# A change to a kernel

A Trainium2 kernel in raw Bass. Each change is traced through the code before it is run; then its result is given, and at the end why.

## The inputs

From the reference program:

~~~python
kernel_name = 'mk_xattn_ffn_d1_seqx_r8_d8a6bd'
~~~

The reference program's inputs, by name, type and shape:

~~~text
x: float32 [4, 512, 128]
ctx_1024: float32 [4, 154, 128]
mask_SxS2_ik0: int32 [512, 154]
L0_xattn_Wq: float32 [128, 128]
L0_xattn_bq: float32 [128]
L0_xattn_Wk: float32 [128, 128]
L0_xattn_bk: float32 [128]
L0_xattn_Wv: float32 [128, 128]
L0_xattn_bv: float32 [128]
L0_xattn_Wo: float32 [128, 128]
L0_xattn_bo: float32 [128]
L0_ffn_Wg: float32 [128, 16]
L0_ffn_W1: float32 [16, 128, 256]
L0_ffn_b1: float32 [16, 256]
L0_ffn_W11: float32 [16, 128, 256]
L0_ffn_b11: float32 [16, 256]
L0_ffn_W2: float32 [16, 256, 128]
L0_ffn_b2: float32 [16, 128]
L0_ffn_Ws1: float32 [128, 512]
L0_ffn_bs1: float32 [512]
L0_ffn_Ws11: float32 [128, 512]
L0_ffn_bs11: float32 [512]
L0_ffn_Ws2: float32 [512, 128]
L0_ffn_bs2: float32 [128]
~~~

## The kernel

This version passes the check below. Parts that the changes do not touch are left out, as marked.

~~~python
from contextlib import ExitStack
import concourse.bass as bass
from concourse import mybir
ALU = mybir.AluOpType
ACT = mybir.ActivationFunctionType
AX = mybir.AxisListType
F32 = mybir.dt.float32
F32R = mybir.dt.float32r
BF16 = mybir.dt.bfloat16
I32 = mybir.dt.int32
U32 = mybir.dt.uint32
P = 128
B, S, D = 4, 512, 128
NH, DK = 16, 8
SK = 154
SKP = 160
NG, HG = 4, 4
NE, H = 16, 256
NX = 18
NT = B * S // P
QT = S // P
TOK = B * S
EPS = 1e-5
MASKED = -float(2 ** 100)
BIG = 1e30
TILES = 2 * TOK // P + NE
SLOTS = TILES * P
RUN = TILES - 1
GROUPS = (0, 4, 5, 1, 6, 7, 2, 8, 9, 3, 10, 11)
FILL = 8
XW = D + 2
C_ID = 0
C_MQ = 128
C_MK = 129
C_SELM = 130
C_SELO = 134
C_EPS = 138
C_DESC = 139
C_UP = 155
C_T128 = 283
C_TILE = C_T128 + NE
C_SPARE = C_TILE + TILES
C_DEST = C_SPARE + TILES
C_QUAD = C_DEST + 2 * NT
C_ROW = C_QUAD + HG
C_FIRST = C_ROW + 1
C_LAST = C_FIRST + 1
C_END = C_LAST + 32
V_BQ, V_BK, V_B1, V_B11 = 0, 4, 8, 12
V_END = 16
CW = SKP + P
WE = 2 * H + 2 * D
WB = 2 * H + 4
WU = WB + D
RP = 5
RW = 8
RH = 3
RF = 8
class Chain:
    def __init__(self, eng, sem):
        self.eng, self.sem, self.base, self.i, self.per, self.k = eng, sem, 0, 0, 0, 0
    def then(self, ins):
        self.k += 1
        ins.then_inc(self.sem, 1)
        self.eng.wait_ge(self.sem, self.i * self.per + (self.base + self.k))
    def enter(self, i, per, first):
        self.base, self.i, self.per, self.k = self.base + self.k - first * per, i, per, 0
    def leave(self, end):
        assert self.k == self.per, (self.k, self.per)
        self.base, self.i, self.per, self.k = self.base + end * self.per, 0, 0, 0
def reach(eng, sem, i, per, k):
    if isinstance(i, int) and i * per + k <= 0:
        return
    eng.wait_ge(sem, i * per + k)
def first_of(i):
    return isinstance(i, int) and i == 0
def block_of(n):
    return 4 * GROUPS[n // 4] + n % 4
def rung(n):
    return sum(block_of(i) >= NE for i in range(n))
def build(nc, x, ctx_t, wq, wk, wv, wo, mask_q, mask_k, bias_cols, bv_rows, bo_rows, bs_rows, wg,
          w_shared, w_up, w_down, consts, out):
    stack = ExitStack()
    with stack:
        def sb(name, shape, dt=F32):
            return stack.enter_context(nc.sbuf_tensor(name, shape, dt))
        def sem(name):
            return stack.enter_context(nc.semaphore(name))
        slot_dram = nc.dram_tensor("slot_rows", (SLOTS, XW), F32, kind="Internal").ap()
        result_dram = nc.dram_tensor("result_rows", (SLOTS + 2 * TOK, D), F32, kind="Internal").ap()
        w_dram = nc.dram_tensor("w_biased", (NE, P, WU), F32, kind="Internal").ap()
        cst = sb("cst", [P, C_END])
        vec = sb("vec", [P, V_END])
        xs = sb("xs", [P, NT, D])
        x_hi, x_lo = sb("x_hi", [P, TOK], F32R), sb("x_lo", [P, TOK], F32R)
        bn, mv = sb("bn", [P, NT, 6]), sb("mv", [P, NT, 2])
        std, rstd, nmr = sb("std", [P, NT]), sb("rstd", [P, NT]), sb("nmr", [P, NT])
        xr = [sb(f"xr{k}", [P, NT, XW]) for k in range(2)]
        lg, top, one1, one2, scr2 = (sb(n, [P, NT, NE]) for n in ("lg", "top", "one1", "one2", "scr2"))
        m1, m2, mi, g1, g2, ex = (sb(n, [P, NT]) for n in ("m1", "m2", "mi", "g1", "g2", "ex"))
        sel = sb("sel", [P, NT, NE], BF16)
        cum, nb, thr = (sb(n, [P, B + 1, NE]) for n in ("cum", "nb", "thr"))
        end, delta, q_new, q_jump = (sb(n, [P, B, NE]) for n in ("end", "delta", "q_new", "q_jump"))
        q_last, q_step = sb("q_last", [P, B + 1, NE]), sb("q_step", [P, NE])
        rank, piece = sb("rank", [P, QT, NE]), sb("piece", [P, QT, NE])
        scr, past = sb("scr", [P, NE, NE]), sb("past", [P, B, NE])
        te_part, te_one, te_col = sb("te_part", [P, B]), sb("te_one", [P, B + 1]), sb("te_col", [P, 1])
        slot_f, slot = sb("slot_f", [P, 2, NT]), sb("slot", [P, 2, NT], U32)
        on_t = sb("on_t", [P, S])
        xn_b = on_t[:, :].rearrange("p (q d) -> p q d", q=QT)
        zero = sb("zero", [P, FILL * XW])
        table_in = sb("table_in", [P, 1])
        bsr = sb("bsr", [P, D])
        wg_s, wg_hl = sb("wg_s", [P, NE]), sb("wg_hl", [P, 2 * NE], F32R)
        w_raw = sb("w_raw", [P, 2, WE])
        up_b, one_b = sb("up_b", [P, P], BF16), sb("one_b", [P, P], BF16)
        w = sb("w", [P, 2, 2, 2 * H], F32R)
        wd = sb("wd", [P, NE, 2 * D])
        wr = sb("wr", [P, NE, WU])
        y_b = sb("y_b", [P, 2, D])
        attention = ExitStack()
        def sa(name, shape, dt=F32):
            return attention.enter_context(nc.sbuf_tensor(name, shape, dt))
        bor, row_nan = sa("bor", [P, D]), sa("row_nan", [P, QT])
        row_any, row_inv = sa("row_any", [P, QT]), sa("row_inv", [P, QT])
        wo_s, bvr, ctx_s = sa("wo_s", [P, D]), sa("bvr", [P, D]), sa("ctx_s", [P, B, CW])
        identb = sa("identb", [P, P], BF16)
        mq_b, mk_b = sa("mq_b", [P, QT, SK], BF16), sa("mk_b", [P, S], BF16)
        wq_hi, wq_lo = sa("wq_hi", [P, NG * P], F32R), sa("wq_lo", [P, NG * P], F32R)
        wk_hi, wk_lo = sa("wk_hi", [P, NG * P], F32R), sa("wk_lo", [P, NG * P], F32R)
        wv_hi, wv_lo = sa("wv_hi", [P, D], F32R), sa("wv_lo", [P, D], F32R)
        mbq, mbk = sa("mbq", [P, NG]), sa("mbk", [P, NG])
        mpad = sa("mpad", [P, 2, QT, P])
        vx, vl = sa("vx", [P, NH, 32]), sa("vl", [P, NG, HG, 32])
        c_hi, c_lo = sa("c_hi", [P, CW], F32R), sa("c_lo", [P, CW], F32R)
        k_part, k_stack = sa("k_part", [P, 2, SKP], F32R), sa("k_stack", [P, 2, SKP])
        ks, ksl = sa("ks", [P, NH, SKP], F32R), sa("ksl", [P, NG, HG, 32], F32R)
        v_all = sa("v_all", [P, 2, D])
        q_part, qs = sa("q_part", [P, 2, S], F32R), sa("qs", [P, NG, S], F32R)
        setup = ExitStack()
        def ss(name, shape, dt=F32):
            return setup.enter_context(nc.sbuf_tensor(name, shape, dt))
        wq_raw, wk_raw, wv_raw = ss("wq_raw", [P, NG * P]), ss("wk_raw", [P, NG * P]), ss("wv_raw", [P, D])
        mq_raw, mk_raw = ss("mq_raw", [P, QT, SK], I32), ss("mk_raw", [P, S], I32)
        setup.close()
        pf = sa("pf", [P, RP, S])
        o_s = sa("o_s", [P, S])
        rinv = sa("rinv", [P, QT, HG])
        on = sa("on", [P, QT, D])
        attention.close()
        te = sb("te", [1, TILES], I32)
        xg = sb("xg", [P, 2, 4, XW])
        wu = sb("wu", [P, RW, WU])
        x_t = sb("x_t", [P, 2, 4 * P])
        gate, dest = sb("gate", [P, TILES]), sb("dest", [P, TILES], U32)
        e_s, e_h = sb("e_s", [P, 2, H]), sb("e_h", [P, RH, H])
        yo = sb("yo", [P, 4, D])
        xo = sb("xo", [P, NT, 2, D])
        f_s, f_h = sb("f_s", [P, 2, S]), sb("f_h", [P, RF, S])
        ps = stack.enter_context(nc.psum_tensor("ps", [P, 8, 512], F32))
        Q_, M_, KS_, ST_, O_, T_ = 0, 1, 2, 4, 6, 7
        AB_, SUM_ = 2, (0, 6)
        TX_, A_, B_, Y_ = 0, 2, 4, 6
        (ld_x, ld_c, ld_w, ld_m, ld_ctx, ld_b, zeroed, dve_step, cleared, scanned, consts_done, whi_done, ln_var, ln_std, ln_step, normed, turned_mm, turned_hi, turned_lo, lgt_mm,
         xn_done, xt_done, xhi_done, xlo_done, ctx_hi_done, ctx_split, k_mm,
         k_part_done, k_stack_done, ks_done, ksl_done, v_mm, v_done, rinv_done, vx_done, vl_done, q_mm,
         q_part_done, qs_done, smax_mm, max_done, mt_mm, qmax_done, st_mm, exp_done, pv_mm, os_done, ot_mm,
         on_done, ont_mm, ont_done, x1_mm, x1_done, w_split, lg_done, ex_in, ex_done, copied, sel_done,
         rank_mm, rank_read, slots_done, sent, tile_known, te_summed, te_mm, a_mm, b_mm, silu_done, h_done, w2_mm,
         x2_done, tx_mm, xgt_done, meta_done, gate_mm, lin_mm, esilu_done, eh_done,
         ey_mm, yo_done, out_done, stored, ld_wk, ld_wq, ld_xr, ld_cr, ld_wr, pool_cleared, bias_done, wlo_done, scaled, wk_split, biased, w_kept, y_summed, ld_d) = (sem(n) for n in (
            "ld_x ld_c ld_w ld_m ld_ctx ld_b zeroed dve_step cleared scanned "
            "consts_done whi_done ln_var ln_std ln_step normed turned_mm turned_hi turned_lo lgt_mm "
            "xn_done xt_done xhi_done xlo_done ctx_hi_done ctx_split k_mm k_part_done "
            "k_stack_done ks_done ksl_done v_mm v_done rinv_done vx_done vl_done q_mm q_part_done qs_done smax_mm "
            "max_done mt_mm qmax_done st_mm exp_done pv_mm os_done ot_mm on_done ont_mm ont_done x1_mm x1_done "
            "w_split lg_done ex_in ex_done copied sel_done rank_mm rank_read slots_done sent tile_known te_summed te_mm a_mm b_mm "
            "silu_done h_done w2_mm x2_done tx_mm xgt_done meta_done "
            "gate_mm lin_mm esilu_done eh_done ey_mm yo_done out_done stored ld_wk ld_wq ld_xr ld_cr ld_wr pool_cleared bias_done wlo_done scaled wk_split biased w_kept y_summed ld_d").split())
        ld_f = [sem(f"ld_f{par}") for par in range(2)]
        ld_g = [sem(f"ld_g{par}") for par in range(2)]
        ld_u = [sem(f"ld_u{r}") for r in range(RW)]
        ld_r = [sem(f"ld_r{c}") for c in range(B)]
        returned = [sem(f"returned{r}") for r in range(4)]
        ident = cst[:, C_ID:C_ID + P]
        def up_weights(n):
            e = block_of(n)
            return wr[:, e, :] if e < NE else wu[:, rung(n) % RW, :]
        block = stack.enter_context(nc.Block())
        @block.sync
        def _(sp):
            sp.dma_start(xs[:, 0:QT, :], x[:, 0:QT, :]).then_inc(ld_x, 16)
            sp.dma_start(cst[:, :], consts).then_inc(ld_c, 16)
            sp.dma_start(wk_raw[:, :], wk).then_inc(ld_wk, 16)
            sp.dma_start(wq_raw[:, :], wq).then_inc(ld_wq, 16)
            sp.dma_start(vec[:, :], bias_cols).then_inc(ld_c, 16)
            sp.dma_start(ctx_s[:, 0:1, :], ctx_t[:, 0:1, :]).then_inc(ld_ctx, 16)
            sp.dma_start(mq_raw[:, :, :], mask_q).then_inc(ld_m, 16)
            sp.dma_start(mk_raw[:, :], mask_k).then_inc(ld_m, 16)
            for dst, src in ((wv_raw, wv), (bvr, bv_rows), (wg_s, wg)):
                sp.dma_start(dst[:, :], src).then_inc(ld_w, 16)
            sp.dma_start(xs[:, QT:NT, :], x[:, QT:NT, :]).then_inc(ld_xr, 16)
            sp.dma_start(ctx_s[:, 1:B, :], ctx_t[:, 1:B, :]).then_inc(ld_cr, 16)
            for dst, src in ((bor, bo_rows), (wo_s, wo)):
                sp.dma_start(dst[:, :], src).then_inc(ld_wr, 16)
            for e in range(2):
                sp.dma_start(w_raw[:, e, :], w_shared[e, :, :]).then_inc(ld_f[e], 16)
            sp.dma_start(bsr[:, :], bs_rows).then_inc(ld_b, 16)
            sp.dma_start(wd[:, :, :], w_down.rearrange("e p n -> p e n")).then_inc(ld_d, 16)
            sp.dma_start(wr[:, :, :], w_up.rearrange("e p n -> p e n")).then_inc(ld_d, 16)
            sp.wait_ge(pool_cleared, 1)
            sp.dma_start(slot_dram.rearrange("(p a s) n -> p a (s n)", p=P, s=FILL),
                         zero[:, :].unsqueeze(1).to_broadcast([P, TILES // FILL, FILL * XW])).then_inc(zeroed, 16)
            rows = slot_dram.rearrange("(g j p) n -> g p j n", p=P, j=4)
            def load_rows(g):
                if g >= 2:
                    sp.wait_ge(tx_mm, g - 1)
                    sp.wait_ge(meta_done, g - 1)
                sp.dma_start(xg[:, g % 2, :, :], rows[GROUPS[g]]).then_inc(ld_g[g % 2], 16)
            ring = [n for n in range(RUN) if block_of(n) >= NE]
            def load_weights(d):
                n = block_of(ring[d])
                e = sp.value_load(te[0:1, n:n + 1], min_val=0, max_val=NE - 1)
                if d >= RW:
                    sp.wait_ge(yo_done, ring[d - RW] + 1)
                sp.dma_start(wu[:, d % RW, :], w_dram[bass.ds(e, 1), :, :].rearrange("a p n -> (a p) n")
                             ).then_inc(ld_u[d % RW], 16)
# ... lines 228 to 236 left out
            d = RW
            for n in range(RUN):
                if n % 4 == 1 and n // 4 + 3 < TILES // 4:
                    load_rows(n // 4 + 3)
# ... lines 241 to 243 left out
            for r in range(4):
                sp.wait_ge(returned[r], (RUN - r + 3) // 4 * 16)
            pairs = result_dram[SLOTS:SLOTS + 2 * TOK, :].rearrange("(p t k) d -> p t k d", t=NT, k=2)
            for c in range(B):
# ... lines 248 to 254 left out
        def _(dve):
            chain = Chain(dve, dve_step)
            link = chain.then
            def statistics(tiles, rows):
                for t, row in zip(tiles, rows):
                    last = dve.bn_stats(bn[:, t, :], row)
                return last
            def block_statistics(c):
                tiles = range(QT * c, QT * c + QT)
                link(statistics(tiles, (xs[:, t, :] for t in tiles)))
                for t in tiles:
                    last = dve.bn_aggr(mv[:, t, :], bn[:, t, :])
                return last
            def scales(count, cols):
                dve.wait_ge(ln_std, count)
                link(dve.reciprocal(rstd[:, cols], std[:, cols]))
                dve.scalar_tensor_tensor(out=nmr[:, cols], in0=mv[:, cols, 0], scalar=-1.0, in1=rstd[:, cols],
                                         op0=ALU.mult, op1=ALU.mult).then_inc(scaled, 1)
            def norm_block(c):
                for t in range(QT):
                    last = dve.tensor_scalar(xn_b[:, t, :], xs[:, t, :], rstd[:, t:t + 1], nmr[:, t:t + 1],
                                             ALU.mult, ALU.add)
                last.then_inc(xn_done, 1)
            def batch_rows(b, nb, q):
                return xs[:, bass.ds((b + nb) * QT + q, 1), :].rearrange("p a d -> p (a d)")
            def batch_statistics(b, nb):
                reach(dve, x1_done, b, 1, nb + 1)
                statistics(range(QT), (batch_rows(b, nb, q) for q in range(QT))).then_inc(ln_step, 1)
                reach(dve, ln_step, b, 3, 3 * nb + 1)
                for q in range(QT):
                    last = dve.bn_aggr(mv[:, q, :], bn[:, q, :])
                last.then_inc(ln_var, 1)
# ... lines 287 to 299 left out
            def batch_low(b, nb):
                reach(dve, turned_hi, b, 1, nb + 1)
                tok = bass.ds((b + nb) * S, S)
                dve.tensor_tensor(x_lo[:, tok], ps[:, T_, :], x_hi[:, tok].bitcast(F32), ALU.subtract).then_inc(turned_lo, 1)
            def four(v, b):
                return v[:, QT * b:QT * b + QT]
            def four_rows(v, b):
                return four(v, b).unsqueeze(2).to_broadcast([P, QT, NE])
            desc = cst[:, C_DESC:C_DESC + NE].unsqueeze(1).to_broadcast([P, QT, NE])
            def largest(b, of, m, one):
                tiles = slice(QT * b, QT * b + QT)
                link(dve.tensor_reduce(four(m, b), of[:, tiles, :], AX.X, ALU.max))
                link(dve.tensor_tensor(one[:, tiles, :], of[:, tiles, :], four_rows(m, b), ALU.is_equal))
            def first_of_largest(b, one):
                tiles = slice(QT * b, QT * b + QT)
                link(dve.tensor_tensor(one[:, tiles, :], one[:, tiles, :], desc, ALU.mult))
                link(dve.tensor_reduce(four(mi, b), one[:, tiles, :], AX.X, ALU.max))
                link(dve.tensor_tensor(one[:, tiles, :], four_rows(mi, b), desc, ALU.is_equal))
            def read_logits(b):
                tiles = slice(QT * b, QT * b + QT)
                dve.wait_ge(lgt_mm, b + 1)
                parts = ps[:, M_, 0:2 * QT * NE].rearrange("p (t a e) -> p t a e", a=2, e=NE)
                link(dve.tensor_copy(lg[:, tiles, :], parts[:, :, 0, :]))
                dve.tensor_tensor(lg[:, tiles, :], parts[:, :, 1, :], lg[:, tiles, :], ALU.add).then_inc(lg_done, 1)
# ... lines 324 to 339 left out
            def gates(b):
                dve.wait_ge(ex_done, b + 1)
                link(dve.tensor_scalar(four(g2, b), four(ex, b), 1.0, None, ALU.add))
                link(dve.reciprocal(four(g1, b), four(g2, b)))
                tiles = slice(QT * b, QT * b + QT)
                dve.tensor_copy(xr[0][:, tiles, D:D + 1], four(g1, b).unsqueeze(2))
                dve.tensor_tensor(xr[1][:, tiles, D:D + 1], four(g1, b).unsqueeze(2), four(ex, b).unsqueeze(2), ALU.mult)
            def per_row(v):
                return v.unsqueeze(1).to_broadcast([P, QT, NE])
            def slots(b, step):
                tiles = slice(QT * b, QT * b + QT)
# ... lines 351 to 379 left out
            def next_blocks(b):
                dve.tensor_scalar(thr[:, b + 1, :], nb[:, b + 1, :], float(P), None, ALU.mult)
                link(dve.scalar_tensor_tensor(out=q_step[:, :], in0=delta[:, b, :], scalar=0.0, in1=q_jump[:, b, :],
                                              op0=ALU.is_gt, op1=ALU.mult))
                link(dve.tensor_tensor(q_last[:, b + 1, :], q_last[:, b, :], q_step[:, :], ALU.add))
            def tile_experts():
                link(dve.tensor_scalar(past[:, :, :], end[:, :, :], cst[:, C_ROW:C_ROW + 1], None, ALU.is_le))
                link(dve.tensor_reduce(te_part[:, :], past[:, :, :], AX.X, ALU.add))
                link(dve.scalar_tensor_tensor(out=te_one[:, 0:B], in0=past[:, :, NE - 1], scalar=-float(NE), in1=te_part[:, :],
                                              op0=ALU.mult, op1=ALU.add))
                dve.tensor_reduce(te_col[:, :], te_one[:, :], AX.X, ALU.add).then_inc(te_summed, 1)
            def low_block(c):
                dve.wait_ge(xhi_done, c + 1)
                dve.tensor_tensor(x_lo[:, c * S:(c + 1) * S], ps[:, T_, :],
                                  x_hi[:, c * S:(c + 1) * S].bitcast(F32), ALU.subtract).then_inc(xlo_done, 1)
            dve.memset(mpad[:, :, :, :], 0.0)
            for v, first in ((cum, 0), (nb, 1), (thr, P)):
                dve.memset(v[:, 0, :], float(first))
            dve.wait_ge(ld_x, 16)
            block_statistics(0).then_inc(ln_var, 1)
# ... lines 400 to 421 left out
            def other_lows():
                dve.wait_ge(whi_done, 4)
                for hi, lo, raw in ((wv_hi[:, :], wv_lo[:, :], wv_raw[:, :]),
                                    (wg_hl[:, 0:NE], wg_hl[:, NE:2 * NE], wg_s[:, :])):
                    last = dve.tensor_tensor(lo, raw, hi.bitcast(F32), ALU.subtract)
                last.then_inc(wlo_done, 1)
# ... lines 428 to 434 left out
            def empty_rows():
                link(dve.tensor_reduce(row_nan[:, :], mq_b[:, :, :], AX.X, ALU.max))
                link(dve.tensor_scalar(row_any[:, :], row_nan[:, :], 0.0, None, ALU.is_equal))
                link(dve.reciprocal(row_inv[:, :], row_any[:, :]))
                link(dve.tensor_tensor(row_nan[:, :], row_any[:, :], row_inv[:, :], ALU.mult))
                link(dve.tensor_scalar(row_nan[:, :], row_nan[:, :], -1.0, None, ALU.add))
            def add_bias(q):
                rows = xs[:, :, :].rearrange("p (b q) d -> p b q d", q=QT)[:, :, q, :]
                return dve.scalar_tensor_tensor(out=rows, in0=rows, scalar=row_nan[:, q:q + 1],
                                                in1=bor[:, :].unsqueeze(1).to_broadcast([P, B, D]),
                                                op0=ALU.add, op1=ALU.add)
            def key_stack(b, m):
                reach(dve, k_part_done, b, 4, m + 1)
                reach(dve, ks_done, b, 16, 4 * m - 4)
                dve.scalar_tensor_tensor(out=k_stack[:, m % 2, :], in0=ps[:, Q_, 0:SKP],
                                         scalar=vec[:, V_BK + m % 4:V_BK + m % 4 + 1], in1=k_part[:, m % 2, :].bitcast(F32),
                                         op0=ALU.add, op1=ALU.subtract).then_inc(k_stack_done, 1)
            def q_stack(b, m):
                reach(dve, q_part_done, b, 4, m + 1)
                reach(dve, st_mm, b, 20, 5 * m + 5 - 20)
                dve.scalar_tensor_tensor(out=qs[:, m % 4, :], in0=ps[:, Q_, :],
                                         scalar=vec[:, V_BQ + m % 4:V_BQ + m % 4 + 1], in1=q_part[:, m % 2, :].bitcast(F32),
                                         op0=ALU.add, op1=ALU.subtract).then_inc(qs_done, 1)
            def row_max(b, m, q):
                for a in range(2):
                    reach(dve, smax_mm, b, 32, 8 * m + 2 * q + a + 1)
                    dve.tensor_reduce(mpad[:, m % 2, q, 96 + 2 * a:98 + 2 * a],
                                      ps[:, KS_ + a, 0:2 * SK].rearrange("p (c k) -> p c k", c=2),
                                      AX.X, ALU.max, negate=True).then_inc(max_done, 1)
# ... lines 464 to 473 left out
            def value_rows(b, nb):
                reach(dve, v_mm, b, 1, nb + 1)
                reach(dve, vx_done, b, 4, 4 * nb)
                reach(dve, vl_done, b, 4, 4 * nb)
                dve.tensor_tensor(v_all[:, :, :], ps[:, M_, 0:2 * D].rearrange("p (a n) -> p a n", a=2),
                                  bvr[:, :].unsqueeze(1).to_broadcast([P, 2, D]), ALU.add).then_inc(v_done, 1)
            def add_attention(b, nb):
                reach(dve, x1_mm, b, 1, nb + 1)
                tiles = bass.ds((b + nb) * QT, QT)
                dve.tensor_tensor(xs[:, tiles, :], ps[:, T_, :].rearrange("p (q d) -> p q d", q=QT), xs[:, tiles, :],
                                  ALU.add).then_inc(x1_done, 1)
            def add_biases(i):
                rows = wr[:, 4 * i:4 * i + 4, WB:WB + D]
                dve.tensor_tensor(rows, rows, bsr[:, :].unsqueeze(1).to_broadcast([P, 4, D]), ALU.add).then_inc(biased, 1)
            def batch(b):
                last = b == B - 1
# ... lines 490 to 589 left out
            def add_shared(c):
                dve.wait_ge(w2_mm, 2 * c + 2)
                rows = xs[:, QT * c:QT * c + QT, :]
                dve.tensor_tensor(rows, ps[:, SUM_[c % 2], :].rearrange("p (q d) -> p q d", q=QT), rows,
                                  ALU.add).then_inc(x2_done, 1)
            def publish_tiles():
                dve.wait_ge(te_mm, 1)
                dve.tensor_copy(te[:, :], ps[0:1, M_, 0:TILES]).then_inc(tile_known, 1)
            last = B - 1
            gates(last - 1)
            slots(last - 1, 0)
            normalize(last, NG - 1)
            slots(last - 1, 1)
            linear_half(0)
            slots(last - 1, 2)
            slots(last - 1, 3)
            add_attention(last, 0)
            linear_half(1)
            batch_statistics(last, 0)
            linear_half(2)
            linear_half(3)
            batch_norm(last, 0)
            slots(last - 1, 4)
            linear_half(4)
            batch_low(last, 0)
            next_blocks(last - 1)
            linear_half(5)
            read_logits(last)
            for step in range(5):
                pick(last, step)
            linear_half(6)
            gates(last)
            linear_half(7)
            for step in range(5):
                slots(last, step)
            linear_half(8)
            tile_experts()
            linear_half(9)
            add_shared(0)
            publish_tiles()
            for k in range(10, 16):
                linear_half(k)
                if k == 13:
                    add_shared(1)
            add_shared(2)
            add_shared(3)
            def meta(g):
                dve.wait_ge(ld_g[g % 2], 16 * (g // 2) + 16)
                cols = slice(4 * g, 4 * g + 4)
                dve.tensor_copy(gate[:, cols].unsqueeze(2), xg[:, g % 2, :, D:D + 1])
                dve.tensor_tensor(dest[:, cols].unsqueeze(2), xg[:, g % 2, :, D + 1:D + 2],
                                  cst[:, C_SPARE + 4 * g:C_SPARE + 4 * g + 4].unsqueeze(2),
                                  ALU.max).then_inc(meta_done, 1)
            def hidden(n):
                dve.wait_ge(lin_mm, n + 1)
                if n >= RH:
                    dve.wait_ge(ey_mm, n - RH + 1)
                for c in range(2):
                    dve.wait_ge(esilu_done, 2 * n + c + 1)
                    cols = slice(P * c, P * c + P)
                    dve.scalar_tensor_tensor(out=e_h[:, n % RH, cols], in0=ps[:, B_ + n % 2, cols],
                                             scalar=up_weights(n)[:, 2 * H + 2 + c:2 * H + 3 + c], in1=e_s[:, n % 2, cols],
                                             op0=ALU.add, op1=ALU.mult).then_inc(eh_done, 1)
            def result(n):
                dve.wait_ge(ey_mm, n + 1)
                dve.wait_ge(meta_done, n // 4 + 1)
                if n >= 4:
                    dve.wait_ge(returned[n % 4], 16 * (n // 4))
                dve.tensor_tensor(y_b[:, n % 2, :], ps[:, Y_ + n % 2, 0:D], up_weights(n)[:, WB:WB + D],
                                  ALU.add).then_inc(y_summed, 1)
                dve.wait_ge(y_summed, n + 1)
                dve.tensor_scalar(yo[:, n % 4, :], y_b[:, n % 2, :], gate[:, n:n + 1], None,
                                  ALU.mult).then_inc(yo_done, 1)
            meta(0)
            for n in range(RUN + 2):
                if n < RUN:
                    hidden(n)
                if n >= 2:
                    result(n - 2)
                if n % 4 == 2 and n // 4 + 1 < TILES // 4:
                    meta(n // 4 + 1)
            for c in range(B):
                dve.wait_ge(ld_r[c], 16)
                rows = xs[:, QT * c:QT * c + QT, :]
                link(dve.tensor_tensor(rows, rows, xo[:, QT * c:QT * c + QT, 0, :], ALU.add))
                dve.tensor_tensor(rows, rows, xo[:, QT * c:QT * c + QT, 1, :], ALU.add).then_inc(out_done, 1)
        @block.gpsimd
        def _(pool):
            def key_stacks(b, m):
                reach(pool, k_stack_done, b, 4, m + 1)
                reach(pool, st_mm, b, 20, 5 * m + 5 - 20)
                for j in range(HG):
                    pool.tensor_scalar(ks[:, HG * (m % 4) + j, :], k_stack[:, m % 2, :],
                                       cst[:, C_SELM + j:C_SELM + j + 1],
                                       cst[:, C_SELO + j:C_SELO + j + 1], ALU.mult, ALU.add).then_inc(ks_done, 1)
                reach(pool, ks_done, b, 16, 4 * m + 4)
                pool.tensor_tensor(ksl[:, m % 4, :, :], ks[:, HG * (m % 4):HG * (m % 4) + HG, P:SKP].bitcast(F32),
                                   cst[:, C_LAST:C_LAST + 32].unsqueeze(1).to_broadcast([P, HG, 32]),
                                   ALU.add).then_inc(ksl_done, 1)
            def context_low(b):
                pool.wait_ge(ctx_hi_done, b + 1)
                pool.tensor_tensor(c_lo[:, :], ctx_s[:, b, :], c_hi[:, :].bitcast(F32), ALU.subtract).then_inc(ctx_split, 1)
            def values(b, m):
                reach(pool, v_done, b, 1, m // 4 + 1)
                reach(pool, pv_mm, b, 20, 5 * m + 5 - 20)
                cols = slice(32 * (m % 4), 32 * (m % 4) + 32)
                pool.tensor_copy(vx[:, HG * (m % 4):HG * (m % 4) + HG, 0:DK],
                                 v_all[:, 0, cols].rearrange("p (h d) -> p h d", d=DK)).then_inc(vx_done, 1)
                pool.tensor_tensor(vl[:, m % 4, :, 0:DK],
                                   v_all[:, 1, cols].rearrange("p (j d) -> p j d", d=DK),
                                   cst[:, C_QUAD:C_QUAD + HG].unsqueeze(2).to_broadcast([P, HG, DK]),
                                   ALU.mult).then_inc(vl_done, 1)
            def split_weights(e):
                pool.wait_ge(ld_f[e], 16)
                pool.tensor_copy(w[:, e, 0, :], w_raw[:, e, 0:2 * H]).then_inc(w_split, 1)
                pool.wait_ge(w_split, 2 * e + 1)
                pool.tensor_tensor(w[:, e, 1, :], w_raw[:, e, 0:2 * H], w[:, e, 0, :].bitcast(F32), ALU.subtract).then_inc(w_split, 1)
            def send(c, pairs):
                pool.wait_ge(slots_done, c + 1)
                pool.wait_ge(copied, c + 1)
                for i in pairs:
                    t, k = QT * c + i // 2, i % 2
                    pool.indirect_dma_start(out=slot_dram[:, :],
                                            out_offset=bass.IndirectOffsetOnAxis(ap=slot[:, k, t:t + 1], axis=0),
                                            in_=xr[k][:, t, :], in_offset=None).then_inc(sent, 16)
            def batch(b):
                last = b == B - 1
                for g in range(NG):
                    if not last or g + 2 < NG:
                        key_stacks(b, g + 2)
                    if not last or g + 1 < NG:
# ... lines 721 to 744 left out
            send(B - 1, range(2 * QT))
            for n in range(RUN):
                pool.wait_ge(yo_done, n + 1)
                pool.indirect_dma_start(out=result_dram[:, :],
                                        out_offset=bass.IndirectOffsetOnAxis(ap=dest[:, n:n + 1], axis=0),
                                        in_=yo[:, n % 4, :], in_offset=None).then_inc(returned[n % 4], 16)
        @block.scalar
        def _(act):
            def std_dev(cols):
                act.activation(std[:, cols], mv[:, cols, 1], ACT.Sqrt, bias=cst[:, C_EPS:C_EPS + 1]).then_inc(ln_std, 1)
            def batch_std(b, nb):
                reach(act, ln_var, b, 1, nb + 3)
                std_dev(slice(0, QT))
            def batch_high(b, nb):
                reach(act, turned_mm, b, 1, nb + 1)
                act.activation(x_hi[:, bass.ds((b + nb) * S, S)], ps[:, T_, :], ACT.Copy).then_inc(turned_hi, 1)
            def copy_rows(b, nb):
                for k in range(2):
                    last = act.activation(xr[k][:, bass.ds((b + nb) * QT, QT), 0:D], xn_b[:, :, :], ACT.Copy)
                last.then_inc(copied, 1)
            def gate_exp(b):
                act.wait_ge(ex_in, b + 1)
                act.activation(ex[:, QT * b:QT * b + QT], m2[:, QT * b:QT * b + QT], ACT.Exp).then_inc(ex_done, 1)
# ... lines 768 to 775 left out
            def high_block(c):
                act.wait_ge(xt_done, c + 1)
                act.activation(x_hi[:, c * S:(c + 1) * S], ps[:, T_, :], ACT.Copy).then_inc(xhi_done, 1)
# ... lines 779 to 788 left out
            def k_hi(b, m):
                reach(act, k_mm, b, 4, m + 1)
                reach(act, k_stack_done, b, 4, m - 1)
                act.activation(k_part[:, m % 2, :], ps[:, Q_, 0:SKP], ACT.Identity, bias=mbk[:, m % 4:m % 4 + 1],
                               scale=cst[:, C_MK:C_MK + 1]).then_inc(k_part_done, 1)
            def q_hi(b, m):
                reach(act, q_mm, b, 4, m + 1)
                reach(act, qs_done, b, 4, m - 1)
                act.activation(q_part[:, m % 2, :], ps[:, Q_, :], ACT.Identity, bias=mbq[:, m % 4:m % 4 + 1],
                               scale=cst[:, C_MQ:C_MQ + 1]).then_inc(q_part_done, 1)
            def q_max_rows(b, m):
                reach(act, mt_mm, b, 4, m + 1)
                act.activation(qs[96:128, m % 4, :], ps[96:128, M_, :], ACT.Copy).then_inc(qmax_done, 1)
            def exponent(b, g, t):
                n = 5 * g + t
                reach(act, st_mm, b, 20, n + 1)
                reach(act, pv_mm, b, 20, n + 1 - RP)
                act.activation(pf[:, n % RP, :], ps[:, ST_ + n % 2, :], ACT.Exp, scale=DK ** -0.5).then_inc(exp_done, 1)
            def context_high(b, nb):
                reach(act, k_mm, b, 4, 4 * nb)
                reach(act, v_mm, b, 1, nb)
                act.activation(c_hi[:, :], ctx_s[:, bass.ds(b + nb, 1), :].rearrange("p a n -> p (a n)"),
                               ACT.Copy).then_inc(ctx_hi_done, 1)
            def outputs(b, g):
                reach(act, pv_mm, b, 20, 5 * g + 5)
                reach(act, ot_mm, b, 4, g)
                act.activation(o_s[:, :], ps[:, O_, :], ACT.Copy).then_inc(os_done, 1)
            def turned_outputs(b, nb):
                reach(act, ont_mm, b, 1, nb + 1)
                reach(act, x1_mm, b, 1, nb)
                act.activation(on_t[:, :], ps[:, T_, :], ACT.Copy).then_inc(ont_done, 1)
# ... lines 820 to 851 left out
                        act.wait_ge(ln_var, 2)
                        std_dev(slice(QT, NT))
                    if b == 0 and g in (1, 2):
                        norm_rows(g + 1)
                    if g == 3 and last:
                        gate_exp(b - 1)
                    if g == 2 and b:
                        copy_rows(b, -1)
                    if g == 1 and b:
                        batch_std(b, -1)
            context_high(0, 0)
            act.wait_ge(ld_w, 48)
            for hi, raw in ((wv_hi[:, :], wv_raw), (wg_hl[:, 0:NE], wg_s)):
                act.activation(hi, raw[:, :], ACT.Copy).then_inc(whi_done, 1)
            high_block(0)
            act.wait_ge(bias_done, 1)
            k_hi(0, 0)
            q_hi(0, 0)
            act.activation(table_in[:, :], zero[:, 0:1], ACT.Exp)
            k_hi(0, 1)
            q_hi(0, 1)
            q_max_rows(0, 0)
            for b in range(B):
                batch(b)
            def silu(k):
                u = k % 4
                act.wait_ge(a_mm, k + 1)
                reach(act, h_done, 0, 0, k - 1)
                act.activation(f_s[:, k % 2, :], ps[:, AB_ + 2 * (k % 2), :], ACT.Silu,
                               bias=vec[:, V_B1 + u:V_B1 + u + 1]).then_inc(silu_done, 1)
            outputs(B - 1, NG - 1)
            silu(0)
            turned_outputs(B - 1, 0)
            silu(1)
            silu(2)
            silu(3)
            batch_std(B - 1, 0)
            silu(4)
            batch_high(B - 1, 0)
            silu(5)
            copy_rows(B - 1, 0)
            silu(6)
            silu(7)
            gate_exp(B - 1)
            for k in range(8, 16):
                silu(k)
            def x_group(g):
                act.wait_ge(tx_mm, g + 1)
                if g >= 2:
                    act.wait_ge(lin_mm, 4 * (g - 1))
                act.activation(x_t[:, g % 2, :], ps[:, TX_ + g % 2, :], ACT.Copy).then_inc(xgt_done, 1)
            def silu_tile(n):
                act.wait_ge(gate_mm, n + 1)
                for c in range(2):
                    if n >= 2:
                        act.wait_ge(eh_done, 2 * (n - 2) + c + 1)
                    cols = slice(P * c, P * c + P)
                    act.activation(e_s[:, n % 2, cols], ps[:, A_ + n % 2, cols], ACT.Silu,
                                   bias=up_weights(n)[:, 2 * H + c:2 * H + c + 1]).then_inc(esilu_done, 1)
            x_group(0)
            for n in range(RUN):
                silu_tile(n)
                if n % 4 == 1 and n // 4 + 1 < TILES // 4:
                    x_group(n // 4 + 1)
        @block.tensor
        def _(pe):
            def split_mm(out_ap, w_hi_ap, w_lo_ap, m_hi_ap, m_lo_ap, start=True, stop=True):
                pe.matmul(out_ap, w_hi_ap, m_hi_ap, start=start, stop=False)
                pe.matmul(out_ap, w_hi_ap, m_lo_ap, start=False, stop=False)
                return pe.matmul(out_ap, w_lo_ap, m_hi_ap, start=False, stop=stop)
            def turn_block(c):
                pe.wait_ge(xn_done, c + 1)
                if c >= 2:
                    pe.wait_ge(on_done, c - 1)
                for q in range(QT):
                    last = pe.transpose(ps[:, T_, P * q:P * q + P], xn_b[:, q, :], ident)
                last.then_inc(xt_done, 1)
            def keep_clock(count):
                for i in range(count):
                    pe.matmul(ps[:, ST_, 0:P], zero[:, 0:P], zero[:, P:2 * P], start=True, stop=True)
            pe.wait_ge(pool_cleared, 1)
            keep_clock(14)
            pe.wait_ge(ld_c, 32)
            def keys(b, m):
                reach(pe, ctx_split, b, 1, m // 4 + 1)
                reach(pe, qs_done, b, 4, m)
                w = slice(P * (m % 4), P * (m % 4) + P)
                split_mm(ps[:, Q_, 0:SKP], wk_hi[:, w], wk_lo[:, w], c_hi[:, 0:SKP], c_lo[:, 0:SKP]).then_inc(k_mm, 1)
            def queries(b, m):
                reach(pe, k_stack_done, b, 4, m + 1)
                if b == 0 and m >= NG:
                    pe.wait_ge(xlo_done, m // 4 + 1)
                tok = bass.ds(b * S + m // 4 * S, S)
                w = slice(P * (m % 4), P * (m % 4) + P)
                split_mm(ps[:, Q_, :], wq_hi[:, w], wq_lo[:, w], x_hi[:, tok], x_lo[:, tok]).then_inc(q_mm, 1)
            def values(b, nb):
                reach(pe, qmax_done, b, 4, 4 * nb)
                reach(pe, lg_done, b, 1, nb - 1)
                for a, w in enumerate((slice(0, P), slice(SKP, SKP + P))):
                    last = split_mm(ps[:, M_, D * a:D * a + D], c_hi[:, w], c_lo[:, w], wv_hi[:, :], wv_lo[:, :])
                last.then_inc(v_mm, 1)
            def score_rows(b, m, q):
                reach(pe, qs_done, b, 4, m + 1)
                reach(pe, ks_done, b, 16, 4 * m + 4)
                for a in range(2):
                    reach(pe, max_done, b, 32, 8 * m + 2 * q + a - 1)
                    o = ps[:, KS_ + a, 0:2 * SK].rearrange("p (c k) -> p c k", c=2)
                    h = HG * (m % 4) + 2 * a
                    pe.matmul(o, identb[:, :], mq_b[:, q:q + 1, :].to_broadcast([P, 2, SK]), start=True, stop=False)
                    pe.matmul(o, qs[0:96, m % 4, P * q:P * q + P], ks[0:96, h:h + 2, 0:SK],
# ... lines 962 to 1043 left out
            def turn_batch(b, nb):
                reach(pe, on_done, b, 4, 4 * nb + 4)
                for q in range(QT):
                    last = pe.transpose(ps[:, T_, P * q:P * q + P], on[:, q, :], ident)
                last.then_inc(ont_mm, 1)
            def project(b, nb):
                reach(pe, ont_done, b, 1, nb + 1)
                for q in range(QT):
                    last = pe.matmul(ps[:, T_, P * q:P * q + P], on_t[:, P * q:P * q + P], wo_s[:, :],
                                     start=True, stop=True)
                last.then_inc(x1_mm, 1)
# ... lines 1055 to 1121 left out
            for b in range(B):
                batch(b)
            def first(k):
                reach(pe, silu_done, 0, 0, k - 1)
                reach(pe, h_done, 0, 0, k - 1)
                e, u, tok = k % 4 // 2, k % 2, slice(k // 4 * S, k // 4 * S + S)
                for m, done in ((0, a_mm), (1, b_mm)):
                    cols = slice(H * m + P * u, H * m + P * u + P)
                    split_mm(ps[:, AB_ + 2 * (k % 2) + m, :], w[:, e, 0, cols], w[:, e, 1, cols], x_hi[:, tok],
                             x_lo[:, tok]).then_inc(done, 1)
            def second(c, tiles):
# ... lines 1133 to 1140 left out
                last.then_inc(w2_mm, 1)
            def tile_row():
                pe.wait_ge(te_summed, 1)
                pe.matmul(ps[:, M_, 0:TILES], te_col[:, :].to_broadcast([P, P]), ident[:, 0:TILES], start=True,
                          stop=True).then_inc(te_mm, 1)
            pe.wait_ge(w_split, 4)
            first(0)
            turn_out(B - 1, NG - 1)
            first(1)
            turn_batch(B - 1, 0)
            project(B - 1, 0)
            first(2)
            first(3)
            first(4)
            first(5)
            turn_normed(B - 1, 0)
            second(0, (0, 1))
            logits(B - 1, 0)
            second(0, (2, 3))
            first(6)
            first(7)
            rank_rows(B - 1)
            first(8)
            second(1, (0, 1))
            second(1, (2, 3))
            first(9)
            first(10)
            tile_row()
            first(11)
            second(2, (0, 1))
            second(2, (2, 3))
            for k in range(12, 16):
                first(k)
            second(3, (0, 1))
            second(3, (2, 3))
            def expert_of(n):
                i = block_of(n)
                return pe.value_load(te[0:1, i:i + 1], min_val=0, max_val=NE - 1) if i >= NE else i
            def turn_rows(g):
                pe.wait_ge(ld_g[g % 2], 16 + 16 * (g // 2))
                if g >= 2:
                    pe.wait_ge(xgt_done, g - 1)
                for j in range(4):
                    last = pe.transpose(ps[:, TX_ + g % 2, P * j:P * j + P], xg[:, g % 2, j, 0:D], ident)
                last.then_inc(tx_mm, 1)
            def up(n):
                g = n // 4
                weights, d = up_weights(n), rung(n)
                if block_of(n) >= NE:
                    pe.wait_ge(ld_u[d % RW], 16 * (d // RW) + 16)
                pe.wait_ge(xgt_done, g + 1)
                rows = x_t[:, g % 2, P * (n % 4):P * (n % 4) + P]
                if n >= 2:
                    pe.wait_ge(esilu_done, 2 * (n - 1))
                for c in range(2):
                    last = pe.matmul(ps[:, A_ + n % 2, P * c:P * c + P], weights[:, P * c:P * c + P], rows,
                                     start=True, stop=True)
                last.then_inc(gate_mm, 1)
                if n >= 2:
                    pe.wait_ge(eh_done, 2 * (n - 1))
                for c in range(2):
                    last = pe.matmul(ps[:, B_ + n % 2, P * c:P * c + P], weights[:, H + P * c:H + P * c + P], rows,
                                     start=True, stop=True)
                last.then_inc(lin_mm, 1)
            def down(n, e):
                pe.wait_ge(eh_done, 2 * n + 2)
                if n >= 2:
                    pe.wait_ge(yo_done, n - 1)
                o = ps[:, Y_ + n % 2, 0:D]
                for c in range(2):
                    last = pe.matmul(o, e_h[:, n % RH, P * c:P * c + P],
                                     wd[:, bass.ds(e, 1), D * c:D * c + D].rearrange("p a n -> p (a n)"),
                                     start=c == 0, stop=c == 1)
                last.then_inc(ey_mm, 1)
            pe.wait_ge(x2_done, B - 1)
            turn_rows(0)
            pe.wait_ge(x2_done, B)
            pe.wait_ge(tile_known, 1)
            pe.wait_ge(ld_d, 32)
            experts = {0: expert_of(0)}
            for n in range(RUN + 2):
                if n % 4 == 1 and n // 4 + 1 < TILES // 4:
                    turn_rows(n // 4 + 1)
                if n < RUN:
                    up(n)
                if 1 <= n < RUN:
                    experts[n] = expert_of(n)
                if n >= 2:
                    down(n - 2, experts.pop(n - 2))
def constants():
    import numpy as np
    c = np.zeros((P, C_END), np.float32)
    p = np.arange(P)
    c[:, C_ID:C_ID + P] = np.eye(P)
    c[:, C_MQ] = p // 32 == 1
    c[:, C_MK] = p // 32 == 2
    for j in range(HG):
        c[:, C_SELM + j] = (p < 96) & ((p % 32) // DK == j)
        c[:, C_SELO + j] = p == 96 + j
    c[:, C_EPS] = EPS
    for j in range(HG):
        c[:, C_QUAD + j] = p // 32 == j
    c[:, C_DESC:C_DESC + NE] = NE - np.arange(NE)
    c[:, C_UP:C_UP + P] = p[:, None] < p[None, :]
    e = np.arange(NE)
    c[:, C_T128:C_T128 + NE] = np.where(e > 0, P * e, -1)
    c[0:NE, C_FIRST] = e
    for i in range(32):
        c[96 + HG + min(i, SK - P), C_LAST + i] = 1
    c[:, C_TILE:C_TILE + TILES] = np.arange(TILES)
    c[:, C_SPARE:C_SPARE + TILES] = P * np.arange(TILES) + p[:, None]
    for k in range(2):
        c[:, C_DEST + NT * k:C_DEST + NT * k + NT] = SLOTS + 2 * (NT * p[:, None] + np.arange(NT)) + k
    c[:, C_ROW] = p
    return c
def kernel(x, ctx_1024, mask_SxS2_ik0, L0_xattn_Wq, L0_xattn_bq, L0_xattn_Wk, L0_xattn_bk, L0_xattn_Wv, L0_xattn_bv,
           L0_xattn_Wo, L0_xattn_bo, L0_ffn_Wg, L0_ffn_W1, L0_ffn_b1, L0_ffn_W11, L0_ffn_b11, L0_ffn_W2, L0_ffn_b2,
           L0_ffn_Ws1, L0_ffn_bs1, L0_ffn_Ws11, L0_ffn_bs11, L0_ffn_Ws2, L0_ffn_bs2):
    import numpy as np
    import concourse.bacc as bacc
    from concourse.bass_utils import run_bass_kernel_spmd
    def stacked(w):
        return np.tile(np.asarray(w).T.reshape(D, NG, 1, 32), (1, 1, 4, 1)).reshape(D, NG * P)
    def stacked_bias(v):
        return np.tile(np.asarray(v).reshape(NG, 1, 32), (1, 4, 1)).reshape(NG, P).T
    def halves(w):
        return np.stack([w[..., 0:H], w[..., H:2 * H]])
    ctx_t = np.zeros((D, B, CW), np.float32)
    c = np.asarray(ctx_1024).transpose(2, 0, 1)
    ctx_t[:, :, 0:SK] = c
    for j in range(HG):
        ctx_t[:, :, SKP + 32 * j:SKP + 32 * j + SK - P] = c[:, :, P:SK]
    mask = np.asarray(mask_SxS2_ik0)
    w1, w11 = halves(L0_ffn_Ws1), halves(L0_ffn_Ws11)
    def chunks(w):
        return np.asarray(w).reshape(-1, 2, P, D).transpose(0, 2, 1, 3).reshape(-1, P, 2 * D)
    b1, b11 = (halves(v).reshape(4, P).T for v in (L0_ffn_bs1, L0_ffn_bs11))
    biases = np.concatenate([np.asarray(v).reshape(NE, 2, P) for v in (L0_ffn_b1, L0_ffn_b11)], axis=1).transpose(0, 2, 1)
    b2 = np.tile(np.asarray(L0_ffn_b2).reshape(NE, 1, D), (1, P, 1))
    arrays = {
        "x": np.asarray(x).reshape(NT, P, D).transpose(1, 0, 2),
# ... lines 1282 to 1289 left out
        "bv_rows": np.tile(np.asarray(L0_xattn_bv), (P, 1)),
        "bo_rows": np.tile(np.asarray(L0_xattn_bo), (P, 1)),
        "bs_rows": np.tile(np.asarray(L0_ffn_bs2), (P, 1)),
# ... lines 1293 to 1300 left out
    aps = [nc.dram_tensor(name, a.shape, mybir.dt.from_np(a.dtype), kind="ExternalInput").ap()
           for name, a in arrays.items()]
    out = nc.dram_tensor("out", (P, NT, D), F32, kind="ExternalOutput").ap()
    build(nc, *aps, out)
    r = run_bass_kernel_spmd(nc, [arrays], core_ids=[0])
    return r.results[0]["out"].transpose(1, 0, 2).reshape(B, S, D)
~~~

## The check

Each version is built for the chip and then run in the instruction-level simulator with its race detector on. The run must end, and the outputs must be finite and agree with the reference within bounds. A version can fail by a data race, a semaphore race, a deadlock, NaN or inf, wrong values, a read of memory that it has not written, or a refusal by the build. The simulator fills memory that was never written with NaN and refuses most reads of bytes that still belong to an earlier tile.

## Change 1, to the kernel above

~~~diff
--- before.py
+++ after.py
@@ -54,7 +54,8 @@
 WU = WB + D
 RP = 5
 RW = 8
-RH = 3
+RH = 5
+LAG = 3
 RF = 8
 class Chain:
     def __init__(self, eng, sem):
@@ -153,7 +154,7 @@
         wu = sb("wu", [P, RW, WU])
         x_t = sb("x_t", [P, 2, 4 * P])
         gate, dest = sb("gate", [P, TILES]), sb("dest", [P, TILES], U32)
-        e_s, e_h = sb("e_s", [P, 2, H]), sb("e_h", [P, RH, H])
+        e_s, e_h = sb("e_s", [P, 4, H]), sb("e_h", [P, RH, H])
         yo = sb("yo", [P, 4, D])
         xo = sb("xo", [P, NT, 2, D])
         f_s, f_h = sb("f_s", [P, 2, S]), sb("f_h", [P, RF, S])
@@ -641,14 +642,13 @@
                                   cst[:, C_SPARE + 4 * g:C_SPARE + 4 * g + 4].unsqueeze(2),
                                   ALU.max).then_inc(meta_done, 1)
             def hidden(n):
-                dve.wait_ge(lin_mm, n + 1)
+                dve.wait_ge(esilu_done, 2 * n + 2)
                 if n >= RH:
                     dve.wait_ge(ey_mm, n - RH + 1)
                 for c in range(2):
-                    dve.wait_ge(esilu_done, 2 * n + c + 1)
                     cols = slice(P * c, P * c + P)
-                    dve.scalar_tensor_tensor(out=e_h[:, n % RH, cols], in0=ps[:, B_ + n % 2, cols],
-                                             scalar=up_weights(n)[:, 2 * H + 2 + c:2 * H + 3 + c], in1=e_s[:, n % 2, cols],
+                    dve.scalar_tensor_tensor(out=e_h[:, n % RH, cols], in0=ps[:, A_ + n % 4, H + P * c:H + P * c + P],
+                                             scalar=up_weights(n)[:, 2 * H + 2 + c:2 * H + 3 + c], in1=e_s[:, n % 4, cols],
                                              op0=ALU.add, op1=ALU.mult).then_inc(eh_done, 1)
             def result(n):
                 dve.wait_ge(ey_mm, n + 1)
@@ -661,11 +661,11 @@
                 dve.tensor_scalar(yo[:, n % 4, :], y_b[:, n % 2, :], gate[:, n:n + 1], None,
                                   ALU.mult).then_inc(yo_done, 1)
             meta(0)
-            for n in range(RUN + 2):
+            for n in range(RUN + LAG):
                 if n < RUN:
                     hidden(n)
-                if n >= 2:
-                    result(n - 2)
+                if n >= LAG:
+                    result(n - LAG)
                 if n % 4 == 2 and n // 4 + 1 < TILES // 4:
                     meta(n // 4 + 1)
             for c in range(B):
@@ -901,12 +901,12 @@
                     act.wait_ge(lin_mm, 4 * (g - 1))
                 act.activation(x_t[:, g % 2, :], ps[:, TX_ + g % 2, :], ACT.Copy).then_inc(xgt_done, 1)
             def silu_tile(n):
-                act.wait_ge(gate_mm, n + 1)
+                act.wait_ge(lin_mm, n + 1)
+                if n >= 4:
+                    act.wait_ge(eh_done, 2 * (n - 4) + 2)
                 for c in range(2):
-                    if n >= 2:
-                        act.wait_ge(eh_done, 2 * (n - 2) + c + 1)
                     cols = slice(P * c, P * c + P)
-                    act.activation(e_s[:, n % 2, cols], ps[:, A_ + n % 2, cols], ACT.Silu,
+                    act.activation(e_s[:, n % 4, cols], ps[:, A_ + n % 4, cols], ACT.Silu,
                                    bias=up_weights(n)[:, 2 * H + c:2 * H + c + 1]).then_inc(esilu_done, 1)
             x_group(0)
             for n in range(RUN):
@@ -1190,22 +1190,19 @@
                     pe.wait_ge(ld_u[d % RW], 16 * (d // RW) + 16)
                 pe.wait_ge(xgt_done, g + 1)
                 rows = x_t[:, g % 2, P * (n % 4):P * (n % 4) + P]
-                if n >= 2:
-                    pe.wait_ge(esilu_done, 2 * (n - 1))
+                if n >= 4:
+                    pe.wait_ge(eh_done, 2 * (n - 3))
                 for c in range(2):
-                    last = pe.matmul(ps[:, A_ + n % 2, P * c:P * c + P], weights[:, P * c:P * c + P], rows,
+                    last = pe.matmul(ps[:, A_ + n % 4, P * c:P * c + P], weights[:, P * c:P * c + P], rows,
                                      start=True, stop=True)
-                last.then_inc(gate_mm, 1)
-                if n >= 2:
-                    pe.wait_ge(eh_done, 2 * (n - 1))
                 for c in range(2):
-                    last = pe.matmul(ps[:, B_ + n % 2, P * c:P * c + P], weights[:, H + P * c:H + P * c + P], rows,
+                    last = pe.matmul(ps[:, A_ + n % 4, H + P * c:H + P * c + P], weights[:, H + P * c:H + P * c + P], rows,
                                      start=True, stop=True)
                 last.then_inc(lin_mm, 1)
             def down(n, e):
                 pe.wait_ge(eh_done, 2 * n + 2)
                 if n >= 2:
-                    pe.wait_ge(yo_done, n - 1)
+                    pe.wait_ge(y_summed, n - 1)
                 o = ps[:, Y_ + n % 2, 0:D]
                 for c in range(2):
                     last = pe.matmul(o, e_h[:, n % RH, P * c:P * c + P],
@@ -1218,15 +1215,15 @@
             pe.wait_ge(tile_known, 1)
             pe.wait_ge(ld_d, 32)
             experts = {0: expert_of(0)}
-            for n in range(RUN + 2):
+            for n in range(RUN + LAG):
                 if n % 4 == 1 and n // 4 + 1 < TILES // 4:
                     turn_rows(n // 4 + 1)
                 if n < RUN:
                     up(n)
                 if 1 <= n < RUN:
                     experts[n] = expert_of(n)
-                if n >= 2:
-                    down(n - 2, experts.pop(n - 2))
+                if n >= LAG:
+                    down(n - LAG, experts.pop(n - LAG))
 def constants():
     import numpy as np
     c = np.zeros((P, C_END), np.float32)
~~~

### Trace

1. The hunks in order.
- Constants: `RH` 3 to 5, new `LAG = 3`.
- `e_s` grows to `[P, 4, H]`, `e_h` to `[P, 5, H]`: 4 KiB more per partition.
- `hidden`: the wait on `lin_mm` and the per-half waits become one wait `esilu_done >= 2n+2`; `in0` moves to bank `A_ + n % 4`, columns 256..511; `e_s` slot `n % 4`.
- VectorE loop: `RUN + LAG` trips, `result(n - 3)`.
- `silu_tile`: waits on `lin_mm` in place of `gate_mm`, and `eh_done >= 2(n-4)+2`; bank `A_ + n % 4`, `e_s` slot `n % 4`.
- `up`: one wait `eh_done >= 2(n-3)`; four matmuls into one bank; the `gate_mm` increment goes.
- `down`: waits on `y_summed` in place of `yo_done`.
- TensorE loop: `RUN + LAG` trips, `down(n - 3)`.

2. Constants. `TILES = 2*2048/128 + 16 = 48`, `RUN = 47`. `A_ + n % 4` gives banks 2..5, the banks of the old `A_` and `B_`; `TX_` keeps 0, 1 and `Y_` 6, 7. The highest column is `H + 128 + 128 = 512`, one bank. Space: no total is formed here; the additions come after `attention.close()`, which frees among others `ks` 10 KiB, `pf` 10 KiB and `qs` 8 KiB.

3. Does one `start=True` matmul spoil another in the shared bank? The Trainium skill, PSUM — Partial Sum Buffer, states that the first matmul of a group clears the written-bits of the bank but not the data. Each of the four matmuls has `start=True, stop=True` and its own 128 columns, so nothing accumulates and all four results stay.

4. Bank exclusion, tile n. TensorE writes, then `last.then_inc(lin_mm, 1)` on the fourth matmul; the Trainium skill, TensorE: Matmul & The Clock Gate, states that matmuls start and end in program order, so `lin_mm >= n+1` covers all four. ScalarE reads after that wait and raises `esilu_done` twice. VectorE waits for `2n+2`, so both ScalarE reads of the bank are over and the linear half is written. Reuse: `up(4)` waits `eh_done >= 2` (`hidden(0)` complete, bank 2), `up(20)` waits 34 (`hidden(16)`), `up(46)` waits 86 (`hidden(42)`, bank 4 both). The three engines never meet in one bank.

5. First use of banks 2..5. `up(0..3)` have no reuse wait; before, `up(0)` and `up(1)` already wrote all four banks without one. They follow `pe.wait_ge(x2_done, B)`, and `add_shared(3)` comes after `linear_half(15)` on VectorE. `linear_half` and `second` are partly left out; the first writes to banks 4, 5 only move later.

6. `e_s` and `e_h`. `silu_tile(4)` waits `eh_done >= 2`, the reads of slot 0 by `hidden(0)`; `silu_tile(46)` waits 86. `hidden(5)` waits `ey_mm >= 1` before overwriting `e_h` slot 0, which `down(0)` read; `hidden(46)` waits 42, `down(41)`, slot 1. Each slot is written before its first read: `down(n)` still waits `eh_done >= 2n+2`.

7. `down` on `y_summed`. `down(2)` writes bank 6 and waits `y_summed >= 1`, raised by the `tensor_tensor` of `result(0)`, the only reader of that bank. The second instruction of `result` touches `y_b`, `gate` and `yo` only. `down(46)` waits 45, `result(44)`, bank 6. `y_b` slot `n % 2` is read by `result(n)` and rewritten by `result(n+2)`; between them VectorE waits `y_summed >= n+2` on a later instruction of its own, in lines that do not change. `y_summed` has one incrementing engine, so each count has one meaning.

8. Cycle among the compute engines? TensorE trip n: `up(n)` needs `hidden(n-4)`; `down(n-3)` needs `hidden(n-3)` and `result(n-5)`. VectorE trip n: `hidden(n)` needs `up(n)` through ScalarE and `down(n-5)` (TensorE trip n-2); `result(n-3)` needs `down(n-3)` (trip n). `result(n-5)` is VectorE trip n-2. TensorE depends only on earlier VectorE trips. `x_group(g+1)` sits after `silu_tile(4g+1)` and needs `lin_mm >= 4g` and `turn_rows(g+1)` at TensorE trip 4g+1; `up(4g+4)` needs it later. No cycle here.

9. Cycle through the sync queue? `load_weights(d)` waits `yo_done >= ring[d-8]+1`. With `GROUPS` the ring is 4..11, 16..23, 28..35, 40..46, 31 entries. d = 8 loads for tile 16 and needs `result(4)`, now VectorE trip 7. d = 12 loads for tile 20 and needs `result(8)`, trip 11; d = 30 loads for tile 46 and needs `result(34)`, trip 37. The distance is 12 tiles throughout. `load_rows(g)` at sync trip 4g-11 needs `meta(g-2)` at VectorE trip 4g-10, whose place is unchanged except that it now follows `result(4g-13)` and not `result(4g-12)`. Where the weight loads sit in that loop is left out. A cycle needs `load_rows(G)` queued behind a load waiting on `result(r)` with r+3 >= 4G-2, the trip of `meta(G)`; `load_rows(G)` is issued at sync trip 4G-11, nine trips earlier, so r would exceed the sync trip by six. In the other direction `load_rows(g)` blocks the queue only until trip 4g-10, one past its own trip.

10. Ring slot `wu[:, d % 8]`. Its readers are `up(n)`, `silu_tile(n)`, `hidden(n)` and `result(n)`; all precede `yo_done >= n+1` through `lin_mm`, `esilu_done`, `eh_done`, `ey_mm` and `y_summed`. The overwrite stays ordered. `hidden(n)` learns of the load through `ld_u`, `lin_mm` and `esilu_done`.

11. Remaining places. `result(n)` waits `meta_done >= n//4+1`; `meta(g)` at trip 4g-2 precedes `result(4g)` at trip 4g+3. The last trip, 49, runs `down(46)` and `result(46)`, so `yo_done` reaches 47. `gate_mm` has no increment and no printed wait left. `x_t` reuse waits on `lin_mm`, unchanged. TensorE holds one more loaded expert value: at trip n those of n-3..n, four against three; the Trainium skill does not say how many registers an engine has. The operands stay legal: one PSUM input per VectorE instruction, fp32, starting at partition 0.

12. Weighing. No printed line leaves an access unordered or a wait unmet. The riskiest new access is the VectorE read of columns 256..511 in the bank ScalarE reads, closed by `dve.wait_ge(esilu_done, 2 * n + 2)`; the next is the bank reuse, closed by `pe.wait_ge(eh_done, 2 * (n - 3))`. What remains open is SBUF space for 4 KiB, the extra register and the unprinted sync lines. The version should pass.

Verdict before the run: it passes the check (chance of passing: 85 in 100).

### Result

The version passed the check. It also gave the right result on a Trainium2 chip.

## Why change 1 passed

A near version failed with a data race:

~~~text
PsumBankConflict: PSUM bank conflict (core 0): Activation READ(ps) and the earlier PE WRITE(ps) both use PSUM bank 2, partitions 0-31, and nothing orders them: the earlier instruction is PE instruction #1058 and engine Activation is only synchronized with PE instructions through #1046.
Prior Instruction I-5307 :  PE Matmult out=[dt.float32@ps_set+1408:[[4096, 128], [1, 128]]] in=[dt.float32@x_t_set+256:[[1024, 128], [1, 128]], dt.float32@wr_set+1416:[[10304, 128], [1, 128]]] start_tensor_calc=True stop_tensor_calc=True tile_size=(128, 128) tile_position=(0, 0)  update:S[gate_mm]++1
[cut]
~~~

From that version to this one (the hunks that bear on the fault; 2 others are left out):

~~~diff
--- before.py
+++ after.py
@@ -163,10 +163,4 @@
         AB_, SUM_ = 2, (0, 6)
         TX_, A_, B_, Y_ = 0, 2, 4, 6
-        def hidden_half(bank, n, c):
-            first = H * (n // 2 % 2) + P * c
-            return ps[:, bank + n % 2, first:first + P]
-        def result_half(n):
-            first = D * (n // 2 % 2)
-            return ps[:, Y_ + n % 2, first:first + D]
         (ld_x, ld_c, ld_w, ld_m, ld_ctx, ld_b, zeroed, dve_step, cleared, scanned, consts_done, whi_done, ln_var, ln_std, ln_step, normed, turned_mm, turned_hi, turned_lo, lgt_mm,
          xn_done, xt_done, xhi_done, xlo_done, ctx_hi_done, ctx_split, k_mm,
@@ -909,10 +902,10 @@
                 act.activation(x_t[:, g % 2, :], ps[:, TX_ + g % 2, :], ACT.Copy).then_inc(xgt_done, 1)
             def silu_tile(n):
-                act.wait_ge(gate_mm, n + 1)
+                act.wait_ge(lin_mm, n + 1)
+                if n >= 4:
+                    act.wait_ge(eh_done, 2 * (n - 4) + 2)
                 for c in range(2):
-                    if n >= 4:
-                        act.wait_ge(eh_done, 2 * (n - 4) + c + 1)
                     cols = slice(P * c, P * c + P)
-                    act.activation(e_s[:, n % 4, cols], hidden_half(A_, n, c), ACT.Silu,
+                    act.activation(e_s[:, n % 4, cols], ps[:, A_ + n % 4, cols], ACT.Silu,
                                    bias=up_weights(n)[:, 2 * H + c:2 * H + c + 1]).then_inc(esilu_done, 1)
             x_group(0)
@@ -1199,20 +1192,17 @@
                 rows = x_t[:, g % 2, P * (n % 4):P * (n % 4) + P]
                 if n >= 4:
-                    pe.wait_ge(esilu_done, 2 * (n - 3))
-                for c in range(2):
-                    last = pe.matmul(hidden_half(A_, n, c), weights[:, P * c:P * c + P], rows,
-                                     start=True, stop=True)
-                last.then_inc(gate_mm, 1)
-                if n >= 4:
                     pe.wait_ge(eh_done, 2 * (n - 3))
                 for c in range(2):
-                    last = pe.matmul(hidden_half(B_, n, c), weights[:, H + P * c:H + P * c + P], rows,
+                    last = pe.matmul(ps[:, A_ + n % 4, P * c:P * c + P], weights[:, P * c:P * c + P], rows,
+                                     start=True, stop=True)
+                for c in range(2):
+                    last = pe.matmul(ps[:, A_ + n % 4, H + P * c:H + P * c + P], weights[:, H + P * c:H + P * c + P], rows,
                                      start=True, stop=True)
                 last.then_inc(lin_mm, 1)
             def down(n, e):
                 pe.wait_ge(eh_done, 2 * n + 2)
-                if n >= 4:
-                    pe.wait_ge(y_summed, n - 3)
-                o = result_half(n)
+                if n >= 2:
+                    pe.wait_ge(y_summed, n - 1)
+                o = ps[:, Y_ + n % 2, 0:D]
                 for c in range(2):
                     last = pe.matmul(o, e_h[:, n % RH, P * c:P * c + P],
~~~

The weak place is PSUM banks 2..5, touched by three engines. The Trainium skill, PSUM — Partial Sum Buffer, gives the rule: two engines collide on one bank and quadrant even at different columns.

The near version's `hidden_half` put tiles n and n+2 in bank `A_ + n % 2`, in different column halves, and `up(n)` waited only for tile n-4 (`esilu_done >= 2 * (n - 3)`, from n = 4). The message's write is `ps_set+1408` = 2·512 + 384, with `x_t_set+256` and `wr_set+1416` = 2·644 + 128: the second gate matmul of `up(2)`, bank 2. The read is `silu_tile(0)`, ordered only by `gate_mm >= 1`, since `silu_tile(2)` and the later even tiles wait for `gate_mm >= 3` or more, which covers that write; the gap from #1046 to #1058 matches 2 + 4 + 4 + 2 = 12 matmuls and transposes. The original kernel also shared that bank between n and n+2, protected by `pe.wait_ge(esilu_done, 2 * (n - 1))`.

This version gives each tile a whole bank, `A_ + n % 4`, so the previous user is tile n-4. `act.wait_ge(lin_mm, n + 1)` follows all four matmuls, `dve.wait_ge(esilu_done, 2 * n + 2)` follows both ScalarE reads, and `pe.wait_ge(eh_done, 2 * (n - 3))` holds the next write until `hidden(n-4)` ends. No chip run of the near version is shown.

The trace in hindsight. The forecast was right. Step 4 decided it, and its counts 2, 34 and 86 hold.

Step 9 has a false bound: "r would exceed the sync trip by six". `turn_rows(G)` also waits on `ld_g`, at TensorE trip 4G-3 and ahead of that trip's `down`, so a cycle needs r+3 >= 4G-3. That is r >= 4G-6, five past sync trip 4G-11.

Steps 5 and 9 rested on left-out lines; step 2 formed no space total. The run settles the doubts of step 12: the 4 KiB fit, the build accepted the fourth expert value, and the sync queue did not deadlock.

To carry over. When a PSUM ring is deepened or repacked, list for each bank every tile that lands in it, whatever its columns. Check that the wait before a matmul names the last reader of the most recent tile in that bank, and that readers on ScalarE and VectorE are ordered against each other.
